# A change to a kernel

A Trainium2 kernel in raw Bass. Each change is traced through the code before it is run; then its result is given, and at the end why.

## The kernel

This version passes the check below. Parts that the changes do not touch are left out, as marked.

~~~python
import concourse.bass as bass
from concourse import mybir
from contextlib import ExitStack
F32 = mybir.dt.float32
I32 = mybir.dt.int32
BF16 = mybir.dt.bfloat16
ALU = mybir.AluOpType
ACT = mybir.ActivationFunctionType
AX = mybir.AxisListType
P = 128
D = 256
KB = D // P
UNROLL = 2
G = 4
CH = 7
GS = 7
SLOTS = 3
# ... lines 18 to 21 left out
PW = 16
RSQRT_SEED = 1597463007.0
ROOT = 16.0
def hold(eng, sem, value, passed):
    base = 0
    if type(sem) is Running:
        sem, base = sem.sem, sem.base
    if type(value) is int:
        if value > 0:
            eng.wait_ge(sem, base + value)
    else:
        eng.wait_ge(sem, value + base)
        eng.sem_inc(passed, 1)
class Running:
    def __init__(self, sem):
        self.sem, self.base = sem, 0
class At:
# ... lines 39 to 54 left out
    def use(self):
        return self.turn * (self.unroll // 2) + self.s // 2
    def alive(self, count):
        return type(self.n) is not int or 0 <= self.n < count
# ... lines 59 to 64 left out
class Chain:
    def __init__(self, eng, sem):
        self.eng, self.sem, self.n = eng, sem, 0
# ... lines 68 to 71 left out
    def go(self, ins):
        self.n += 1
        ins.then_inc(self.sem, 1)
        return self.n
    def need(self, n):
        self.eng.wait_ge(self.sem, n)
# ... lines 78 to 85 left out
def rsqrt(nc, link, y, v, a, times=1.0):
    V = nc.vector
# ... lines 88 to 106 left out
    V = nc.vector
# ... lines 108 to 126 left out
    V = nc.vector
# ... lines 128 to 139 left out
    V = nc.vector
# ... lines 141 to 151 left out
def gnn_program(nc, x, src, dst, edge_weight, W1, a_src1, a_dst1, b1, W2, a_src2, a_dst2, b2,
                Wq, Wk, Wv, WL, bL, mag_w, mag_b, attn_w, W6, b6, W7, b7, Wp, bp, out):
    N, E = x.shape[0], src.shape[0]
    NC = -(-E // (P * CH))
    T = NC * CH
    EP = T * P
    HQ = 4
    NS = T // GS
    SE = GS * P
    OOB = N + 4096
    NG = T // G
    U = -(-N // (G * P))
    UPART = (N - (U - 1) * G * P) // G
    NCOL = G * U
    assert ROOT * ROOT == D
    assert NCOL <= 512 and N % G == 0 and T % G == 0 and T % GS == 0
    def dram(name, shape):
        return nc.dram_tensor(name, shape, F32, kind="Internal").ap()
# ... lines 170 to 179 left out
    PLACE = nc.dram_tensor("PLACE", (N, PW), I32, kind="Internal").ap()
    DSTF = dram("DSTF", (T, P))
    CONT = dram("CONT", (T, P))
    PEN = dram("PEN", (EP + P,))
    ctx = ExitStack()
    with ctx:
        def sb(name, shape, dt=F32, on=ctx):
            return on.enter_context(nc.sbuf_tensor(name, shape, dt))
        ident = sb("ident", [P, P])
        last_row = sb("last_row", [P, P])
        dst_col = sb("dst_col", [P, T])
        ew = sb("ew", [P, T])
        norm = sb("norm", [P, T])
        index = sb("index", [P, T, 10], I32)
# ... lines 194 to 215 left out
        dst_before = sb("dst_before", [P, T])
        t7_const = sb("t7_const", [P, D])
        hl_score = sb("hl_score", [P, T])
        def running(name, count=2):
            return [Running(ctx.enter_context(nc.semaphore(f"{name}{i}"))) for i in range(count)]
# ... lines 221 to 227 stand in the diff
            def __enter__(self):
                Phase.count += 1
                self.tag = f"_{Phase.count}"
                self.st = ExitStack()
# ... lines 232 to 235 left out
            def sem(self, name):
                s = self.st.enter_context(nc.semaphore(name + self.tag))
                self.sems.append(s)
                return s
            def slots(self, name, n):
                return [self.sem(f"{name}{k}") for k in range(n)]
            def sb(self, name, shape, dt=F32):
                return sb(name + self.tag, shape, dt, self.st)
            def ps(self, name, shape, dt=F32):
                return self.st.enter_context(nc.psum_tensor(name + self.tag, shape, dt))
# ... lines 246 to 253 left out
        with Phase() as ph:
# ... lines 255 to 274 left out
            with nc.Block() as block:
# ... lines 276 to 291 left out
                def _(sp):
# ... lines 293 to 335 left out
                    sp.dma_start(PEN[EP:EP + P].rearrange("(a n) -> a n", a=1), pen[0:1, 0, :]).then_inc(s_dr, 16)
                    sp.wait_ge(s_dr, 48 * NB + 16)
                @block.gpsimd
                def _(pool):
# ... lines 340 to 349 left out
                    nc.gpsimd.memset(ident[:, :], 0.0).then_inc(s_id, 1)
                    nc.gpsimd.memset(last_row[:, :], 0.0).then_inc(s_id, 1)
                    pool.wait_ge(s_id, 2)
                    nc.gpsimd.affine_select(out=ident[:, :], in_=ident[:, :], compare_op=ALU.not_equal, fill=1.0,
                                            base=0, pattern=[[-1, P]], channel_multiplier=1).then_inc(s_id, 1)
# ... lines 355 to 392 left out
                def _(dve):
                    link = Chain(dve, s_ch)
                    V = nc.vector
                    dve.wait_ge(s_ids, counted["ids"])
# ... lines 397 to 426 left out
                    for w, a, b in ((w1, av[0], av[1]), (w2, av[2], av[3])):
                        for off, vec in ((D, a), (D + 4, b)):
                            for k in range(KB):
                                link(V.tensor_tensor(prod[:, k, :], w[:, k, 0:D], vec[:, :], ALU.mult))
                                link(V.tensor_reduce(w[:, k, off:off + 4],
                                                     prod[:, k, :].rearrange("p (h c) -> p h c", h=4),
                                                     axis=AX.X, op=ALU.add))
# ... lines 434 to 454 left out
                    link(V.tensor_scalar(place_ix[:, :, 1], tmp[:, :], float(PW), None, ALU.mult))
                    link(V.tensor_tensor(tmp[:, :], dst_col[:, :], next_col[:, :], ALU.is_equal))
                    link(V.scalar_tensor_tensor(index[:, :, 2], tmp[:, :], float(OOB), dst_col[:, :],
# ... lines 458 to 463 left out
                    link(V.tensor_tensor(cont[:, 1:T], dst_col[:, 1:T], tmp[:, 0:T - 1], ALU.is_equal))
# ... lines 465 to 468 left out
                    link(V.tensor_tensor(pen[:, :, 1:P], rows[1][:, :, 1:P], rows[1][:, :, 0:P - 1], ALU.is_equal))
                    link(V.tensor_copy(pen[:, :, 0], rows[0][:, :, 0]))
                    link(V.tensor_scalar(pen[:, :, :], pen[:, :, :], -1.0, BIG, ALU.add, ALU.mult))
                    dve.sem_inc(s_cont, 1)
# ... lines 473 to 492 stand in the diff
            t7_out = ph.sem("t7_out")
# ... lines 494 to 560 stand in the diff
            xin = ph.sb("xin", [P, 4, G, D])
            x1 = ph.sb("x1", [P, 4, G, D])
            h1 = ph.sb("h1", [P, G, D])
            h2 = ph.sb("h2", [P, 2, G, D])
            f1o = ph.sb("f1o", [P, 2, G, F1W])
# ... lines 566 to 570 left out
            sq = ph.sb("sq", [P, G, D])
            ho = ph.sb("ho", [P, 2, G, F2W])
            x3o = ph.sb("x3o", [P, 2, G, D])
            oo = ph.sb("oo", [P, 2, G, D])
# ... lines 575 to 578 left out
            n2, em, th = ph.sb("n2", [P, 2, G]), ph.sb("em", [P, 2, G]), ph.sb("th", [P, G])
            fac, un, unc = ph.sb("fac", [P, 2, G]), ph.sb("un", [P, G]), ph.sb("unc", [P, G])
            ga, gb, gc = ph.sb("ga", [P, G]), ph.sb("gb", [P, G]), ph.sb("gc", [P, G])
            warm = ph.sb("warm", [P, 1])
            share = -(-T // U)
            assert T % share == 0
# ... lines 585 to 590 stand in the diff
            f1_out, f2_out, h2_out = ph.slots("f1_out", 2), ph.slots("f2_out", 2), ph.slots("h2_out", 2)
# ... lines 592 to 598 stand in the diff
                np_ = UPART if at.n == U - 1 else P
                return (table[at.n * G * P:at.n * G * P + G * np_, :].rearrange("(p r) w -> p (r w)", r=G), np_)
            def flat(t, slot, np_):
                return t[0:np_, slot, :, :].rearrange("p r w -> p (r w)")
            def wide(row, w, r):
# ... lines 604 to 608 left out
            READ = {"b": s["f2_h"], "a": s["f1_h"], "c": s["hr_h"]}
            def turns_before(at, stage):
                if type(at.n) is not int:
                    return at.n * 6 + 2 * (TURN.index(stage) - sum(TURN_LAG.values()))
                stages = [(m, TURN_LAG[k]) for m in range(at.n) for k in TURN]
                stages += [(at.n, TURN_LAG[k]) for k in TURN[:TURN.index(stage)]]
# ... lines 615 to 622 left out
            with nc.Block() as block:
                @block.sync
                def _(sp):
# ... lines 626 to 632 left out
                    def unit(at):
# ... lines 634 to 637 left out
                        if j.alive(U):
# ... lines 639 to 641 left out
                            sp.dma_start(view, flat(f1o, j.slot, np_)).then_inc(f1_out[j.slot], 16)
                        j = at.back(6)
                        if j.alive(U):
                            view, np_ = rows_of(HL, j)
                            hold(sp, s["ho"], j.n + 1, ps)
                            sp.dma_start(view, flat(ho, j.slot, np_)).then_inc(hl_out[j.slot], 16)
                            view, np_ = rows_of(out, j)
                            hold(sp, s["oo"], j.n + 1, ps)
                            sp.dma_start(view, flat(oo, j.slot, np_)).then_inc(o_out[j.slot], 16)
# ... lines 651 to 675 left out
                    for k in range(2):
                        sp.wait_ge(xd_out[k], 16 * ((T // share + 1 - k) // 2))
# ... lines 678 to 681 left out
                def _(pool):
                    pp = ph.passed["pool"]
                    nc.gpsimd.memset(f1o[:, :, :, :], 0.0)
                    nc.gpsimd.memset(ho[:, :, :, 258:F2W], 1.0)
                    nc.gpsimd.iota(low_i[:, :], [[1, 1]], base=N - P, channel_multiplier=1)
                    nc.gpsimd.memset(warm[:, :], 0.0).then_inc(s["pad"], 1)
                    pool.wait_ge(s["pad"], 1)
                    bound = pool.to_reg(N * PW - 1)
                    cells = PLACE.rearrange("n (w a) -> (n w) a", a=1)
                    last_node = pool.to_reg(N - 1)
                    def fetch_targets(n):
                        if n < T // share:
                            hold(pool, xd_out[n % 2], 16 * (n // 2), pp)
                            for t in range(share):
                                tile = n * share + t
                                nc.gpsimd.indirect_dma_start(
# ... lines 698 to 716 stand in the diff
                @block.tensor
                def _(pe):
                    pp = ph.passed["pe"]
                    def turn_half(rows_t, q, turns):
                        bank = tp[q]
                        hold(pe, s["t_h"], turns + (q - 1), pp)
                        for r in range(2):
                            for k in range(KB):
                                last = nc.tensor.transpose(bank[:, 2 * r + k, :],
                                                           rows_t[:, 2 * q + r, k * P:(k + 1) * P], ident[:, :])
                        last.then_inc(s["tp_h"], 1)
                    def multiply_half(at, stage, q, turns, lhs, w, sem, bias=None):
# ... lines 729 to 731 left out
                        for r in range(2):
                            for k in range(KB):
                                last = nc.tensor.matmul(mm[PAIR[stage, q]][:, r, 0:F2W], lhs[:, q, 2 * r + k, :],
# ... lines 735 to 764 left out
                def _(act):
                    pa = ph.passed["act"]
                    act.wait_ge(s["pad"], 1)
                    nc.scalar.activation(warm[:, :], warm[:, :], ACT.Exp).then_inc(s["warm"], 1)
                    act.wait_ge(s["warm"], 1)
                    def copy_turned(at, stage, j, k, halves=(0, 1)):
                        hold(act, s[f"mm{stage}_h"], j.n * 2, pa)
                        for q in halves:
                            hold(act, s["tp_h"], turns_before(at, stage) + (q + 1), pa)
                            nc.scalar.activation(tt[k][:, q, :, :], tp[q][:, :, :], ACT.Copy).then_inc(s["t_h"], 1)
                    def unit(at):
# ... lines 776 to 788 left out
                        if d.alive(U):
                            hold(act, s["ho"], d.n - 1, pa)
                            hold(act, s["x3"], d.n - 1, pa)
                            for q in range(2):
                                hold(act, s["mmc_h"], d.n * 2 + (q + 1), pa)
                                nc.scalar.activation(hr[:, d.slot, 2 * q:2 * q + 2, :], mm[PAIR["c", q]][:, :, 0:F2W],
                                                     ACT.Copy).then_inc(s["hr_h"], 1)
# ... lines 796 to 802 left out
                        if e.alive(U):
                            hold(act, s["unc"], e.n + 1, pa)
                            nc.scalar.activation(th[:, :], unc[:, :], ACT.Tanh).then_inc(s["tanh"], 1)
                        if z.alive(U):
                            hold(act, s["zm"], z.n + 1, pa)
                            nc.scalar.activation(zm[:, :, :], zm[:, :, :], ACT.Exp, scale=-1.0).then_inc(s["exp"], 1)
# ... lines 809 to 816 left out
                        if d.alive(U):
# ... lines 818 to 823 left out
                            nc.scalar.activation(em[:, d.slot, :], em[:, d.slot, :], ACT.Exp, scale=-1.0)\
                                .then_inc(s["sq"], 1)
                        if c.alive(U):
                            copy_turned(at, "c", c, 2)
                        if e.alive(U):
# ... lines 829 to 832 left out
                            last.then_inc(s["ho"], 1)
                    pipeline(act, U, 5, unit, 4)
                @block.vector
                def _(dve):
# ... lines 837 to 880 left out
                    def unit(at):
                        a, z, b, c, d, e, f = (at.back(k) for k in range(7))
                        link.restart()
                        if f.alive(U):
                            hold(dve, s["x3"], f.n + 1, pv)
                            hold(dve, o_out[f.slot], 16 * f.use, pv)
                            V.tensor_tensor(oo[:, f.slot, :, :], x3o[:, f.slot, :, :], wide(gcn_const, D, G),
                                            ALU.add).then_inc(s["oo"], 1)
                        if at.back(-1).alive(U):
                            x_stats(at.back(-1))
                        if e.alive(U):
# ... lines 892 to 897 left out
                            last.then_inc(s["x3"], 1)
# ... lines 899 to 930 left out
                            dve.sem_inc(s["unc"], 1)
# ... lines 932 to 937 left out
                    V.tensor_copy(low_f[:, :], low_i[:, :]).then_inc(s["low"], 1)
# ... lines 939 to 941 left out
        class EdgePass(Phase):
# ... lines 943 to 953 left out
                self.warm = self.sb("warm", [P, 1])
# ... lines 955 to 961 left out
            def step(self, *names):
                for k in names:
                    self.done[k] = self.sem(k)
# ... lines 965 to 985 left out
            def gather(self, pool, at, k, bound, free, count):
                pp, (table, col) = self.passed["pool"], self.gathers[k]
                hold(pool, free, count, pp)
                for t in range(G):
                    tile = at.n * G + t
                    nc.gpsimd.indirect_dma_start(
                        out=self.got[k][:, at.slot, t, :], out_offset=None, in_=table,
                        in_offset=bass.IndirectOffsetOnAxis(ap=index[:, tile, col:col + 1], axis=0),
                        bounds_check=bound[k], oob_is_err=False).then_inc(self.got_in[k][at.slot].sem, 16)
            def gathered(self, eng, at, k, passed):
                hold(eng, self.got_in[k][at.slot], 16 * G * (at.use + 1), passed)
            def scatter_rows(self, pool, at, bound):
# ... lines 998 to 1000 left out
                for t in range(G):
                    tile = at.n * G + t
                    nc.gpsimd.indirect_dma_start(
                        out=self.out, in_=self.put[:, at.slot, t, :], in_offset=None,
                        out_offset=bass.IndirectOffsetOnAxis(ap=index[:, tile, 2:3], axis=0),
                        bounds_check=bound, oob_is_err=False).then_inc(self.put_out[at.slot].sem, 16)
# ... lines 1007 to 1030 left out
            def accumulate(self, pe, at, t):
# ... lines 1032 to 1042 left out
                before = self.rows[:, sl, t - 1, :] if t else self.rows[:, 1 - sl, G - 1, :]
# ... lines 1044 to 1064 left out
        def edge_rows(table, n, tiles=G):
            first = table.shape[0] - EP
            return table[bass.ds(n * (tiles * P) + first, tiles * P), :].rearrange("(t p) w -> p t w", p=P)
        class SoftPass(Phase):
            def __init__(self, heads, kinds, width, src, dst, out):
                self.kinds, self.h, self.width, self.src, self.dst, self.out = kinds, heads, width, src, dst, out
            def __enter__(self):
                Phase.__enter__(self)
                H = self.h
# ... lines 1074 to 1083 left out
                    self.aim = self.sb("aim", [P, SLOTS, GS, self.dst[0].shape[1]])
# ... lines 1085 to 1089 left out
                self.warm = self.sb("warm", [P, 1])
                self.acc = [self.ps(f"acc{k}", [P, 512]) for k in range(2)]
                self.turned = self.ps("turned", [P, 1024])
                self.back = self.ps("back", [P, GS + 1, H])
# ... lines 1094 to 1100 left out
            def step(self, *names):
                for k in names:
                    self.done[k] = self.sem(k)
# ... lines 1104 to 1116 left out
            def start_pool(self, pool):
# ... lines 1118 to 1120 left out
                nc.gpsimd.memset(self.warm[:, :], 0.0).then_inc(self.done["start"], 1)
                pool.wait_ge(self.done["start"], 1)
            def start_act(self, act):
                act.wait_ge(self.done["start"], 1)
                nc.scalar.activation(self.warm[:, :], self.warm[:, :], ACT.Exp).then_inc(self.done["warm"], 1)
                act.wait_ge(self.done["warm"], 1)
# ... lines 1127 to 1130 left out
            def gather(self, pool, n, k, bound, free, count):
# ... lines 1132 to 1136 left out
                for t in range(GS):
                    nc.gpsimd.indirect_dma_start(
                        out=buf[:, n % SLOTS, t, :], out_offset=None, in_=table,
                        in_offset=bass.IndirectOffsetOnAxis(ap=index[:, n * GS + t, col:col + 1], axis=0),
                        bounds_check=bound[k], oob_is_err=False).then_inc(arrived[n % SLOTS].sem, 16)
# ... lines 1142 to 1163 left out
            def end_stores(self, sp, *stored):
                for group in (self.put_out, *stored):
                    for k in range(2):
                        sp.wait_ge(group[k], 16 * ((NS + 1 - k) // 2))
            def gat_scores(self, dve, link, n, own):
                V, H = nc.vector, self.h
                self.gathered(dve, n)
                s, g = n % SLOTS, self.got[:, n % SLOTS, :, :]
                aim = self.aim[:, s, :, own:own + 2 * H]
# ... lines 1173 to 1179 left out
            def turn_scores(self, pe, n):
# ... lines 1181 to 1184 left out
                last.then_inc(self.done["turned"], 1)
# ... lines 1186 to 1207 left out
            def differences(self, dve, n):
                V, H, K = nc.vector, self.h, self.kinds
# ... lines 1210 to 1217 left out
            def carried(self, dve, n):
# ... lines 1219 to 1223 left out
                V, H, before = nc.vector, self.h, self.rows[:, 1 - n % 2, GS - 1, :]
# ... lines 1225 to 1268 left out
            def gat_output(self, dve, link, n, o, den, own=None):
                V, H = nc.vector, self.h
# ... lines 1271 to 1280 left out
                no = link.go(last)
                link.need(nd)
                link(V.reciprocal(den, den))
                link.need(no)
# ... lines 1285 to 1289 left out
        def within(n):
            return 0 <= n < NS
        def every(depth, body):
            for n in range(NS + depth):
                body(n)
# ... lines 1295 to 1301 stand in the diff
            den = ph.sb("den", [P, GS, HQ])
            gt = ph.sb("gt", [P, 2, KB, P])
# ... lines 1304 to 1309 stand in the diff
                    ph.start_pool(pool)
                    bound = [pool.to_reg(N - 1), pool.to_reg(N - 1)]
                    def group(n):
                        if within(n):
                            ph.gather(pool, n, 0, bound, d["acc"], (n - 2) * GS)
                            ph.gather(pool, n, 1, bound, d["own"], n - 2)
                    every(0, group)
                @block.sync
# ... lines 1318 to 1323 stand in the diff
                        if within(n):
                            ph.control(sp, n)
                        j = n - 4
                        if within(j):
                            ph.store(sp, j, F2, ph.put[:, j % 2, :, :], d["put"], (j + 1) * GS, ph.put_out)
                    every(4, group)
                    ph.end_stores(sp)
                @block.vector
                def _(dve):
# ... lines 1333 to 1345 stand in the diff
                            ph.select(dve, b).then_inc(d["msg"], 1)
                        if within(c):
                            hold(dve, d["exp"], c + 1, None)
                            for k in PIECES:
                                last = V.scalar_tensor_tensor(o[:, c % SLOTS, k, :], zm[:, k, :], -1.0,
                                                              o[:, c % SLOTS, k, :], ALU.add, ALU.max)
                            last.then_inc(d["g"], 1)
                        if within(b):
                            hold(dve, d["tp"], (b - 2) * GS, None)
                            for k in PIECES:
                                last = V.tensor_tensor(by_head(o[:, b % SLOTS, k, :], HQ),
                                                       by_head(ph.aim[:, b % SLOTS, k, 0:D], HQ),
                                                       per_head(ph.w_own(b)[:, k, :], D // HQ), ALU.mult)
                            last.then_inc(d["own"], 1)
                        if within(a):
                            ph.segment_most(dve, link, a)
                        if within(x):
                            hold(dve, d["crow"], x + 1 if x == NS - 1 else x + 2, None)
                            hold(dve, d["own"], x + 1, None)
                            ph.gat_output(dve, link, x, o[:, x % SLOTS, :, :], den[:, :, :]).then_inc(d["x"], 1)
                        if within(a):
                            ph.differences(dve, a)
                    every(3, group)
                    link.restart()
                    link(V.tensor_scalar(norm[:, :], norm[:, :], 1e-12, None, ALU.add))
                    take(rsqrt(nc, link, ra[:, :], norm[:, :], rb[:, :]))
# ... lines 1372 to 1377 stand in the diff
                            ph.turn_scores(pe, a)
                        for t in range(GS + 2):
                            if within(b) and t < GS:
                                ph.accumulate(pe, b, t)
                            if within(a) and t == 3:
                                ph.turn_back(pe, a)
                            if within(c) and 1 <= t <= GS:
# ... lines 1385 to 1387 left out
                                hold(pe, d["gt"], m - 1, None)
                                turn(nc, o[:, c % SLOTS, t - 1, :], tp[m % 2]).then_inc(d["tp"], 1)
                            if within(c) and t >= 2:
                                m = c * GS + (t - 2)
                                hold(pe, d["gt"], m + 1, None)
                                hold(pe, d["put"], m, None)
                                nc.tensor.matmul(mm[:, 0:F2W], gt[:, m % 2, 0, :], w2[:, 0, :], start=True, stop=False)
                                nc.tensor.matmul(mm[:, 0:D], ones3[:, :], b2_parts[:, :], start=False, stop=False)
                                nc.tensor.matmul(mm[:, 0:F2W], gt[:, m % 2, 1, :], w2[:, 1, :], start=False, stop=True)\
                                    .then_inc(d["mm"], 1)
                    every(3, group)
                @block.scalar
                def _(act):
                    ph.start_act(act)
                    def group(n):
# ... lines 1403 to 1405 left out
                        for t in range(GS + 2):
                            if within(b) and t < GS:
                                ph.take_rows(act, b, t)
                            if within(c) and 1 <= t <= GS:
# ... lines 1410 to 1412 left out
                                nc.scalar.activation(gt[:, m % 2, :, :], tp[m % 2][:, :, :], ACT.Copy).then_inc(d["gt"], 1)
# ... lines 1414 to 1420 left out
                            if within(x) and t == 6:
                                hold(act, d["x"], x + 1, None)
                                hold(act, d["g"], x, None)
                                nc.scalar.activation(zm[:, :, :], o[:, x % SLOTS, :, :], ACT.Relu, scale=-1.0)\
                                    .then_inc(d["neg"], 1)
                                hold(act, d["neg"], x + 1, None)
                                nc.scalar.activation(zm[:, :, :], zm[:, :, :], ACT.Exp, scale=-1.0)\
                                    .then_inc(d["exp"], 1)
                    every(3, group)
        with SoftPass(HQ, 2, D + HQ, (F2, 7), (F2.rearrange("n (q w) -> (n q) w", w=8), 6), H2) as ph:
# ... lines 1431 to 1433 left out
            x1 = ph.sb("x1", [P, 2, GS, D])
# ... lines 1435 to 1439 left out
            gt = ph.sb("gt", [P, 2, KB, P])
            qo = ph.sb("qo", [P, 2, GS, D])
            tp = [ph.ps(f"tp{k}", [P, KB, P]) for k in range(2)]
            qm = ph.ps("qm", [P, D])
            with nc.Block() as block:
                @block.gpsimd
                def _(pool):
                    ph.start_pool(pool)
                    bound = [pool.to_reg(N + EP - 1), pool.to_reg((N + EP) * 33 - 1)]
# ... lines 1449 to 1475 left out
                def _(dve):
# ... lines 1477 to 1479 left out
                    def group(n):
# ... lines 1481 to 1500 left out
                        if within(x):
                            for k in PIECES:
                                last = V.tensor_tensor(row[:, k, :], row[:, k, :], xe[:, k, :], ALU.add)
                            last.then_inc(d["x1"], 1)
# ... lines 1505 to 1514 left out
                def _(pe):
                    def group(n):
# ... lines 1517 to 1519 left out
                        for t in range(GS + 2):
# ... lines 1521 to 1524 left out
                            if within(e) and 1 <= t <= GS:
# ... lines 1526 to 1528 left out
                                turn(nc, ph.put[:, e % 2, t - 1, :], tp[m % 2]).then_inc(d["tp"], 1)
                            if within(e) and t >= 2:
# ... lines 1531 to 1533 left out
                                product(qm[:, :], gt[:, m % 2, :, :], wq).then_inc(d["qm"], 1)
                    every(4, group)
                @block.scalar
                def _(act):
                    ph.start_act(act)
                    def group(n):
# ... lines 1540 to 1551 left out
                        for t in range(GS + 2):
                            if within(b) and t < GS:
                                ph.take_rows(act, b, t)
                            if within(e) and 1 <= t <= GS:
# ... lines 1556 to 1558 left out
                                nc.scalar.activation(gt[:, m % 2, :, :], tp[m % 2][:, :, :], ACT.Copy).then_inc(d["gt"], 1)
# ... lines 1560 to 1567 left out
        with EdgePass(D + NH, [(H2, 7), (Q2, 8)], HL) as ph:
# ... lines 1569 to 1583 left out
            sq = ph.sb("sq", [P, G, D])
            em, n2, fac = ph.sb("em", [P, 2, G]), ph.sb("n2", [P, 2, G]), ph.sb("fac", [P, G])
# ... lines 1586 to 1588 left out
            tp = [ph.ps(f"tp{k}", [P, KB, P]) for k in range(2)]
            kv = [ph.ps(f"kv{k}", [P, 2 * D]) for k in range(2)]
            tp3 = ph.ps("tp3", [P, KB, P])
            mm = ph.ps("mm", [P, 512])
            xe_in, x2_out = ph.slots("xe_in", 2), ph.slots("x2_out", 2)
            with nc.Block() as block:
                @block.gpsimd
                def _(pool):
                    ph.start_pool(pool)
                    bound = [pool.to_reg(table.shape[0] - 1) for table, col in ph.gathers]
# ... lines 1599 to 1780 left out
        with SoftPass(1, 1, 259, (HL, 7), None, X3) as ph:
# ... lines 1782 to 1786 left out
            sq = ph.sb("sq", [P, GS, D])
            den, n2, th = ph.sb("den", [P, GS]), ph.sb("n2", [P, 2, GS]), ph.sb("th", [P, GS])
            var, ra, rt = ph.sb("var", [P, GS]), ph.sb("ra", [P, GS]), ph.sb("rt", [P, GS])
            unc = ph.sb("unc", [P, GS])
            ga, gb, gc = ph.sb("ga", [P, GS]), ph.sb("gb", [P, GS]), ph.sb("gc", [P, GS])
            he_in, xe_in = ph.sem("he_in"), ph.sem("xe_in")
            TB = T // 2
# ... lines 1794 to 1797 left out
            sums = ph.sb("sums", [TB, 2, 2])
# ... lines 1799 to 1819 left out
                V.tensor_copy(sums[:, 1, :], fill[:, :, 0]).then_inc(d["tile_sums"], 1)
# ... lines 1821 to 1836 left out
                pe.wait_ge(d["tile_sums"], 1)
# ... lines 1838 to 1851 left out
            with nc.Block() as block:
                @block.gpsimd
                def _(pool):
                    ph.start_pool(pool)
                    bound = [pool.to_reg(N + EP - 1)]
# ... lines 1857 to 1919 left out
                            V.tensor_tensor(unc[:, :], var[:, :], rt[:, :], ALU.mult).then_inc(d["unc"], 1)
# ... lines 1921 to 1982 left out
        class TurnedPass(Phase):
# ... lines 1984 to 1999 left out
            def step(self, *names):
                for k in names:
                    self.done[k] = self.sem(k)
# ... lines 2003 to 2006 left out
            def gather(self, pool, at, bound, free, count):
                hold(pool, free, count, self.passed["pool"])
                for t in range(G):
                    tile = at.n * G + t
                    nc.gpsimd.indirect_dma_start(
                        out=self.got[:, at.slot, t, :], out_offset=None, in_=self.table,
                        in_offset=bass.IndirectOffsetOnAxis(ap=index[:, tile, self.col:self.col + 1], axis=0),
                        bounds_check=bound, oob_is_err=False).then_inc(self.got_in[at.slot].sem, 16)
            def gathered(self, eng, at, passed):
                hold(eng, self.got_in[at.slot], 16 * G * (at.use + 1), passed)
            def select(self, dve, at):
# ... lines 2018 to 2022 left out
                for t in range(G):
                    col = bass.ds(at.n * G + t, 1)
# ... lines 2025 to 2038 left out
            def carry_on(self, dve, at, t):
# ... lines 2040 to 2043 left out
                for k in range(KB):
                    before = (self.agg[:, sl, k, t * P - 1:t * P] if t else
# ... lines 2046 to 2058 left out
        with TurnedPass(X3, 7, T7) as ph:
# ... lines 2060 to 2068 left out
            with nc.Block() as block:
                @block.gpsimd
                def _(pool):
                    nc.gpsimd.memset(ph.agg[:, :, :, :], 0.0).then_inc(d["start"], 1)
                    bound = pool.to_reg(ph.table.shape[0] - 1)
# ... lines 2074 to 2287 left out
~~~

## The check

Each version is built for the chip and then run in the instruction-level simulator with its race detector on. The run must end, and the outputs must be finite and agree with the reference within bounds. A version can fail by a data race, a semaphore race, a deadlock, NaN or inf, wrong values, a read of memory that it has not written, or a refusal by the build. The simulator fills memory that was never written with NaN and refuses most reads of bytes that still belong to an earlier tile. The race detector takes semaphore waits and drains, with what follows from them, as order. Queue order serves between TensorE's matmuls and transposes, except in the row-tile case below; on another engine it does not order a compute instruction's write after an earlier compute instruction's read, whatever the distance. It also counts as data races, when nothing orders them, two engines on one PSUM bank and 32-partition quadrant, reads included; two matmuls from different row tiles of one tiling mode into one bank and quadrant; and two Pool instructions in which different Q7 cores both read or both write the same 16 partitions, the cores being counted from each operand's start partition. A wait on an engine's compute instruction covers its earlier compute instructions. Most reads of SBUF or PSUM bytes last written under another tensor's name are refused, padding included.

## Change 1, to the kernel above

~~~diff
--- before.py
+++ after.py
@@ -221,7 +221,7 @@
         gathered_in = [running("gathered_a", SLOTS), running("gathered_b", SLOTS)]
         scattered_out = running("scattered")
         xd_in = running("xd_in")
-        placed = ctx.enter_context(nc.semaphore("placed"))
+        placed = [ctx.enter_context(nc.semaphore(f"placed{k}")) for k in range(2)]
         place_in = ctx.enter_context(nc.semaphore("place_in"))
         class Phase:
             count = 0
@@ -473,20 +473,19 @@
         NP_ = next(k for k in range(P, 0, -1) if N % k == 0)
         NJ = N // NP_
         deg_stack = ExitStack()
-        deg = sb("deg", [P, NCOL, 2], on=deg_stack)
+        deg = sb("deg", [P, NCOL], on=deg_stack)
         with Phase() as ph:
             iota_i = ph.sb("iota_i", [P, NCOL if NCOL > P else P], I32)
             iota_f = ph.sb("iota_f", [P, NCOL if NCOL > P else P])
             ids = ph.sb("ids", [P, T], I32)
             bits = ph.sb("bits", [P, T], I32)
             high = ph.sb("high", [P, T], I32)
-            lo_f = [ph.sb(f"lo_f{k}", [P, T]) for k in range(2)]
-            hi_f = [ph.sb(f"hi_f{k}", [P, T]) for k in range(2)]
-            hot_lo = ph.sb("hot_lo", [P, 2, G, 2, P])
-            hot_hi = ph.sb("hot_hi", [P, 2, G, 2, NCOL])
-            ps_deg = [ph.ps(f"ps_deg{k}", [P, NCOL]) for k in range(2)]
+            lo_f = ph.sb("lo_f", [P, T])
+            hi_f = ph.sb("hi_f", [P, T])
+            hot_lo = ph.sb("hot_lo", [P, 2, G, P])
+            hot_hi = ph.sb("hot_hi", [P, 2, G, NCOL])
+            ps_deg = ph.ps("ps_deg", [P, NCOL])
             own_row = ph.sb("own_row", [NP_, NJ, PW], I32)
-            edge_row = ph.sb("edge_row", [P, T, PW], I32)
             place_out = ph.sem("place_out")
             s_iota, s_ch = ph.sem("s_iota"), ph.sem("s_ch")
             hots_ready, hots_used = ph.sem("hots_ready"), ph.sem("hots_used")
@@ -494,67 +493,52 @@
             with nc.Block() as block:
                 @block.sync
                 def _(sp):
-                    sp.wait_ge(s_iota, 3)
+                    sp.wait_ge(s_iota, 2)
                     sp.dma_start(PLACE.rearrange("(p j) w -> p (j w)", p=NP_),
                                  own_row[:, :, :].rearrange("p j w -> p (j w)")).then_inc(place_out, 16)
                     sp.dma_start(T7[0:P, :], t7_const[:, :]).then_inc(t7_out, 16)
                     sp.wait_ge(t7_out, 16)
+                    sp.wait_ge(place_out, 16)
                 @block.gpsimd
                 def _(pool):
                     nc.gpsimd.iota(iota_i[:, :], [[1, iota_i.shape[1]]], base=0, channel_multiplier=0)\
                         .then_inc(s_iota, 1)
                     nc.gpsimd.iota(own_row[:, :, :], [[1, NJ], [0, PW]], base=0, channel_multiplier=NJ)\
                         .then_inc(s_iota, 1)
-                    nc.gpsimd.iota(edge_row[:, :, :], [[P, T], [0, PW]], base=N, channel_multiplier=1)\
-                        .then_inc(s_iota, 1)
-                    bound = pool.to_reg(N - 1)
-                    pool.wait_ge(s_iota, 3)
-                    pool.wait_ge(place_out, 16)
-                    for t in range(T):
-                        nc.gpsimd.indirect_dma_start(
-                            out=PLACE, in_=edge_row[:, t, :], in_offset=None,
-                            out_offset=bass.IndirectOffsetOnAxis(ap=index[:, t, 2:3], axis=0),
-                            bounds_check=bound, oob_is_err=False).then_inc(placed, 16)
-                    pool.wait_ge(placed, 16 * T)
+                    pool.wait_ge(s_iota, 2)
                 @block.vector
                 def _(dve):
                     link = Chain(dve, s_ch)
                     V = nc.vector
                     dve.wait_ge(s_iota, 1)
                     link(V.tensor_copy(iota_f[:, :], iota_i[:, :]))
-                    for k, nodes in ((0, 0), (1, 1)):
-                        link(V.tensor_scalar(ids[:, :], index[:, :, nodes], 2, 127,
-                                             ALU.logical_shift_right, ALU.bitwise_and))
-                        link(V.tensor_copy(lo_f[k][:, :], ids[:, :]))
-                        link(V.tensor_scalar(ids[:, :], index[:, :, nodes], 9, 2,
-                                             ALU.logical_shift_right, ALU.logical_shift_left))
-                        link(V.tensor_scalar(bits[:, :], index[:, :, nodes], 3, None, ALU.bitwise_and))
-                        link(V.tensor_tensor(high[:, :], ids[:, :], bits[:, :], ALU.bitwise_or))
-                        link(V.tensor_copy(hi_f[k][:, :], high[:, :]))
+                    link(V.tensor_scalar(ids[:, :], index[:, :, 0], 2, 127, ALU.logical_shift_right, ALU.bitwise_and))
+                    link(V.tensor_copy(lo_f[:, :], ids[:, :]))
+                    link(V.tensor_scalar(ids[:, :], index[:, :, 0], 9, 2, ALU.logical_shift_right,
+                                         ALU.logical_shift_left))
+                    link(V.tensor_scalar(bits[:, :], index[:, :, 0], 3, None, ALU.bitwise_and))
+                    link(V.tensor_tensor(high[:, :], ids[:, :], bits[:, :], ALU.bitwise_or))
+                    link(V.tensor_copy(hi_f[:, :], high[:, :]))
                     def group(at):
                         hold(dve, hots_used, at.n - 1, ph.passed["dve"])
                         for t in range(G):
-                            col = bass.ds(at.n * G + t, 1)
-                            for k in range(2):
-                                V.tensor_scalar(hot_lo[:, at.slot, t, k, :], iota_f[:, 0:P], lo_f[k][:, col],
-                                                ew[:, col], ALU.is_equal, ALU.mult)
-                                last = V.tensor_scalar(hot_hi[:, at.slot, t, k, :], iota_f[:, 0:NCOL],
-                                                       hi_f[k][:, col], None, ALU.is_equal)
+                            col = at.n * G + t
+                            V.tensor_scalar(hot_lo[:, at.slot, t, :], iota_f[:, 0:P], lo_f[:, col:col + 1],
+                                            ew[:, col:col + 1], ALU.is_equal, ALU.mult)
+                            last = V.tensor_scalar(hot_hi[:, at.slot, t, :], iota_f[:, 0:NCOL], hi_f[:, col:col + 1],
+                                                   None, ALU.is_equal)
                         last.then_inc(hots_ready, 1)
                     pipeline(dve, NG, 0, group)
                     dve.wait_ge(hots_used, NG)
-                    for k in range(2):
-                        link(V.tensor_copy(deg[:, :, k], ps_deg[k][:, :]))
+                    link(V.tensor_copy(deg[:, :], ps_deg[:, :]))
                 @block.tensor
                 def _(pe):
                     def group(at):
                         hold(pe, hots_ready, at.n + 1, ph.passed["pe"])
                         for t in range(G):
-                            first = type(at.n) is int and at.n + t == 0
-                            end = type(at.n) is int and at.n * G + t == T - 1
-                            for k in range(2):
-                                last = nc.tensor.matmul(ps_deg[k][:, :], hot_lo[:, at.slot, t, k, :],
-                                                        hot_hi[:, at.slot, t, k, :], start=first, stop=end)
+                            tile = at.n * G + t
+                            last = nc.tensor.matmul(ps_deg[:, :], hot_lo[:, at.slot, t, :], hot_hi[:, at.slot, t, :],
+                                                    start=(tile == 0), stop=(tile == T - 1))
                         last.then_inc(hots_used, 1)
                     pipeline(pe, NG, 0, group)
         with Phase() as ph:
@@ -585,6 +569,7 @@
             xd = ph.sb("xd", [P, 2, share, D])
             xd_out = ph.slots("xd_out", 2)
             low_i, low_f = ph.sb("low_i", [P, 1], I32), ph.sb("low_f", [P, 1])
+            edge_row = ph.sb("edge_row", [P, 2, GS, PW], I32)
             tp = [ph.ps(f"tp{k}", [P, 4, P]) for k in range(2)]
             mm = [ph.ps(f"mm{k}", [P, 2, 512]) for k in range(3)]
             x_in = ph.slots("x_in", 4)
@@ -592,7 +577,7 @@
             hl_out, x3_out, o_out = ph.slots("hl_out", 2), ph.slots("x3_out", 2), ph.slots("o_out", 2)
             s = {k: ph.sem(k) for k in (
                 "ch", "deg", "stats", "h1_h", "h2", "zm", "exp", "g", "tp_h", "t_h", "mma_h", "mmb_h", "mmc_h",
-                "f1_h", "f2_h", "hr_h", "em", "sq", "x1", "unc", "tanh", "x3", "ho", "oo", "warm", "pad", "low")}
+                "f1_h", "f2_h", "hr_h", "em", "sq", "x1", "unc", "tanh", "x3", "ho", "oo", "warm", "pad", "low", "edge")}
             def rows_of(table, at):
                 if type(at.n) is not int:
                     return table[bass.ds(at.n * (G * P), G * P), :].rearrange("(p r) w -> p (r w)", r=G), P
@@ -698,19 +683,37 @@
                                     out=xd[:, n % 2, t, :], out_offset=None, in_=x,
                                     in_offset=bass.IndirectOffsetOnAxis(ap=index[:, tile, 1:2], axis=0),
                                     bounds_check=last_node, oob_is_err=False).then_inc(xd_in[n % 2].sem, 16)
+                    look = 3
+                    assert NS + -(-T // look) <= U
+                    def scatter_places(n):
+                        hold(pool, placed[n % 2], 16 * GS * (n // 2), pp)
+                        nc.gpsimd.iota(edge_row[:, n % 2, :, :], [[P, GS], [0, PW]], base=N + n * SE,
+                                       channel_multiplier=1).then_inc(s["edge"], 1)
+                        pool.wait_ge(s["edge"], n + 1)
+                        for t in range(GS):
+                            tile = n * GS + t
+                            nc.gpsimd.indirect_dma_start(
+                                out=PLACE, in_=edge_row[:, n % 2, t, :], in_offset=None,
+                                out_offset=bass.IndirectOffsetOnAxis(ap=index[:, tile, 2:3], axis=0),
+                                bounds_check=last_node, oob_is_err=False).then_inc(placed[n % 2], 16)
                     def find_places(n):
-                        for t in range(n * share, min((n + 1) * share, T)):
+                        if n == 0:
+                            for k in range(2):
+                                pool.wait_ge(placed[k], 16 * GS * ((NS + 1 - k) // 2))
+                        for t in range(n * look, min((n + 1) * look, T)):
                             for k in range(2):
                                 nc.gpsimd.indirect_dma_start(
                                     out=place[:, t, k:k + 1], out_offset=None, in_=cells,
                                     in_offset=bass.IndirectOffsetOnAxis(ap=place_ix[:, t, k:k + 1], axis=0),
                                     bounds_check=bound, oob_is_err=False).then_inc(place_in, 16)
                     def unit(at):
-                        if at.alive(U):
-                            hold(pool, f1_out[at.slot], 16 * at.use, pp)
-                            nc.gpsimd.tensor_copy(f1o[:, at.slot, :, 264:266], deg[:, bass.ds(at.n * G, G), :])\
-                                .then_inc(s["deg"], 1)
-                        find_places(at.n)
+                        hold(pool, f1_out[at.slot], 16 * at.use, pp)
+                        nc.gpsimd.tensor_copy(f1o[:, at.slot, :, 264], deg[:, at.n * G:(at.n + 1) * G])\
+                            .then_inc(s["deg"], 1)
+                        if at.n < NS:
+                            scatter_places(at.n)
+                        else:
+                            find_places(at.n - NS)
                         fetch_targets(at.n)
                     unrolled(pool, U, 0, unit)
                     pool.wait_ge(place_in, 32 * T)
@@ -1295,7 +1298,8 @@
         def by_head(a, h):
             return a.rearrange("p t (h c) -> p t h c", h=h)
         with SoftPass(HQ, 2, D + HQ, (F1, 0), (F1, 1), F2) as ph:
-            ph.step("own", "x", "neg", "exp", "g", "tp", "gt", "mm")
+            ph.step("own", "x", "neg", "exp", "g", "tp", "gt", "mm", "ew_turned", "sums", "sums_turned", "tile_sums",
+                    "carry_turned", "ends", "ends_turned", "tile_ends", "end_turned", "filled", "filled_turned")
             d = ph.done
             o = ph.sb("o", [P, SLOTS, GS, D])
             zm = ph.sb("zm", [P, GS, D])
@@ -1304,6 +1308,87 @@
             tp = [ph.ps(f"tp{k}", [P, KB, P]) for k in range(2)]
             mm = ph.ps("mm", [P, 512])
             ra, rb = ph.sb("ra", [P, T]), ph.sb("rb", [P, T])
+            TB = T // 2
+            assert T % 2 == 0 and TB <= P
+            deg_in = ph.sb("deg_in", [P, T])
+            same = ph.sb("same", [TB, 2, 2, P])
+            total = ph.sb("total", [TB, 2, P])
+            ends = ph.sb("ends", [TB, 2, P])
+            pair = ph.sb("pair", [TB, 2, 2])
+            pair_row = ph.sb("pair_row", [1, 2, T])
+            tile_row = ph.sb("tile_row", [1, T + 1])
+            into = ph.sb("into", [TB, 2])
+            same_in = ph.sem("same_in")
+            wide_ps = ph.turned[:, 0:512]
+            small_ps = ph.turned[:, 512:1024]
+            def incoming_totals(dve, link):
+                V = nc.vector
+                before, after = same[:, 0, :, :], same[:, 1, :, :]
+                def across(sums, turned, over, back, forward):
+                    dve.wait_ge(d[turned], 1)
+                    link(V.tensor_copy(pair_row[:, :, :].rearrange("a s t -> a (s t)"), small_ps[0:1, 0:2 * T]))
+                    out = tile_row[:, 1:T + 1] if forward else tile_row[:, 0:T][:, ::-1]
+                    step = 1 if forward else -1
+                    V.tensor_tensor_scan(out, pair_row[:, 0, ::step], pair_row[:, 1, ::step], 0.0, ALU.mult, ALU.add)\
+                        .then_inc(d[over], 1)
+                    dve.wait_ge(d[back], 1)
+                    link(V.tensor_copy(into[:, :], small_ps[0:TB, 0:2]))
+                dve.wait_ge(same_in, 32)
+                link(V.tensor_scalar(same[:, :, :, :], same[:, :, :, :], -1.0, None, ALU.is_ge))
+                V.tensor_reduce(pair[:, 0, :], before, axis=AX.X, op=ALU.min)
+                link(V.memset(tile_row[:, 0:1], 0.0))
+                dve.wait_ge(d["ew_turned"], 1)
+                for k in range(2):
+                    n = link.go(V.tensor_tensor_scan(total[:, k, :], before[:, k, :], wide_ps[0:TB, k * 256:k * 256 + P],
+                                                     0.0, ALU.mult, ALU.add))
+                link.need(n)
+                V.tensor_copy(pair[:, 1, :], total[:, :, P - 1]).then_inc(d["sums"], 1)
+                across("sums", "sums_turned", "tile_sums", "carry_turned", True)
+                for k in range(2):
+                    n = link.go(V.tensor_tensor_scan(total[:, k, :], before[:, k, :], wide_ps[0:TB, k * 256:k * 256 + P],
+                                                     into[:, k:k + 1], ALU.mult, ALU.add))
+                V.tensor_reduce(pair[:, 0, :], after, axis=AX.X, op=ALU.min)
+                link(V.memset(tile_row[:, T:T + 1], 0.0))
+                link(V.tensor_scalar(ends[:, :, :], after, -1.0, 1.0, ALU.mult, ALU.add))
+                link.need(n)
+                link(V.tensor_tensor(ends[:, :, :], ends[:, :, :], total[:, :, :], ALU.mult))
+                for k in range(2):
+                    n = link.go(V.tensor_tensor_scan(total[:, k, ::-1], after[:, k, ::-1], ends[:, k, ::-1], 0.0,
+                                                     ALU.mult, ALU.add))
+                link.need(n)
+                V.tensor_copy(pair[:, 1, :], total[:, :, 0]).then_inc(d["ends"], 1)
+                across("ends", "ends_turned", "tile_ends", "end_turned", False)
+                for k in range(2):
+                    last = V.tensor_tensor_scan(total[:, k, ::-1], after[:, k, ::-1], ends[:, k, ::-1], into[:, k:k + 1],
+                                                ALU.mult, ALU.add)
+                last.then_inc(d["filled"], 1)
+                dve.wait_ge(d["filled_turned"], 1)
+                link(V.tensor_copy(deg_in[:, :], wide_ps[:, 0:T]))
+            def turn_for_totals(pe):
+                def turn_pairs(ready, turned):
+                    pe.wait_ge(d[ready], 1)
+                    for c in range(2):
+                        for k in range(2):
+                            last = nc.tensor.transpose(small_ps[0:1, c * T + k * TB:c * T + (k + 1) * TB],
+                                                       pair[:, c, k:k + 1], ident[0:TB, 0:TB])
+                    last.then_inc(d[turned], 1)
+                def turn_carry(ready, turned, first):
+                    pe.wait_ge(d[ready], 1)
+                    for k in range(2):
+                        last = nc.tensor.transpose(small_ps[0:TB, k:k + 1],
+                                                   tile_row[:, first + k * TB:first + (k + 1) * TB], ident[0:1, 0:1])
+                    last.then_inc(d[turned], 1)
+                for k in range(2):
+                    last = nc.tensor.transpose(wide_ps[0:TB, k * 256:k * 256 + P], ew[:, k * TB:(k + 1) * TB], ident[:, :])
+                last.then_inc(d["ew_turned"], 1)
+                turn_pairs("sums", "sums_turned")
+                turn_carry("tile_sums", "carry_turned", 0)
+                turn_pairs("ends", "ends_turned")
+                turn_carry("tile_ends", "end_turned", 1)
+                pe.wait_ge(d["filled"], 1)
+                for k in range(2):
+                    last = nc.tensor.transpose(wide_ps[:, k * TB:(k + 1) * TB], total[:, k, :], ident[0:TB, 0:TB])
+                last.then_inc(d["filled_turned"], 1)
             with nc.Block() as block:
                 @block.gpsimd
                 def _(pool):
@@ -1318,6 +1403,9 @@
                 def _(sp):
                     def group(n):
                         if n == 0:
+                            for k in range(2):
+                                sp.dma_start(same[:, k, :, :], PEN[k:EP + k].rearrange("(b i p) -> i b p", b=2, p=P))\
+                                    .then_inc(same_in, 16)
                             ph.penalties(sp, 0)
                         if within(n + 1):
                             ph.penalties(sp, n + 1)
@@ -1333,13 +1421,14 @@
                     link = Chain(dve, d["ch"])
                     V = nc.vector
                     ph.start_dve(dve, link)
+                    incoming_totals(dve, link)
                     def group(n):
                         link.restart()
                         a, b, x, c = n, n - 1, n - 2, n - 3
                         if within(a):
                             ph.gat_scores(dve, link, a, D)
                             V.tensor_tensor(norm[:, a * GS:(a + 1) * GS], ph.got[:, a % SLOTS, :, 264],
-                                            ph.aim[:, a % SLOTS, :, 265], ALU.mult)
+                                            deg_in[:, a * GS:(a + 1) * GS], ALU.mult)
                         if within(b):
                             ph.carried(dve, b)
                             ph.gat_message(dve, b)
@@ -1372,6 +1461,7 @@
                     link(V.tensor_tensor(norm[:, :], ra[:, :], ew[:, :], ALU.mult))
                 @block.tensor
                 def _(pe):
+                    turn_for_totals(pe)
                     def group(n):
                         a, b, c = n, n - 1, n - 3
                         if within(a):
~~~

### Trace

1. The hunks, in order.
- `placed` becomes two semaphores.
- The first phase loses the second index of `deg`, `lo_f`, `hi_f`, `hot_lo`, `hot_hi` and `ps_deg`, and loses `edge_row`.
- Its blocks: SP waits for 2 iotas and then for `place_out`; Pool loses the scatter into PLACE; DVE and PE use plain integer slices.
- The node phase gains `edge_row` [P,2,GS,PW], semaphore `edge`, `scatter_places`, a new `find_places` and a one-column copy of `deg`.
- The first SoftPass gains 11 steps, `same_in`, eight buffers, views of `ph.turned`, `incoming_totals` and `turn_for_totals`.
- SP loads `same`; DVE and PE call the new functions; `norm` reads `deg_in`, not `aim[..., 265]`.

2. Sizes. N and E are not printed. N=20000, E=10000 serve as trial numbers: NC=12, T=84, NS=12, NG=21, U=40, NCOL=160, TB=42, share=3. Then `assert NS + -(-T // look) <= U` reads 12+28<=40 and holds exactly. T=84 is even, and T % 4 and T % 7 are both 0.

3. First phase, SP and Pool. PLACE used to be initialised, waited for by Pool, and scattered into. Now SP issues the store and ends with `sp.wait_ge(place_out, 16)`, so the store has landed before the phase ends. `s_iota` gets two increments; SP and Pool wait for 2, and DVE waits for 1, the first iota of one in-order queue. No wait for 3 remains.

4. First phase, DVE and PE. `hold(dve, hots_used, at.n - 1, ...)` guards two slots: n=0 and 1 are free, n=2 waits for 1, n=20 waits for 19. `ps_deg` takes 160*4=640 bytes, one bank. The start flag is at tile 0 and the stop flag at 83; only one group is open in that bank. `deg[p, hi]` holds the source sum alone, from `index[:, :, 0]`. Question: is `at.n` an int inside `pipeline`? The old lines allowed for a register (`type(at.n) is int`, `bass.ds`), and the new `tile == 0` and `col:col + 1` want an int. The body of `pipeline` is left out, so this stays a residual risk and not a finding.

5. Node phase, scatter. `unrolled(pool, U, 0, unit)` ran `range(n * share, ...)` before, so `at.n` is an int there, and depth 0 makes `alive` redundant. n=0: no wait, iota into slot 0, `edge` reaches 1, wait 1, then 7 DMAs add 112 to `placed[0]`. n=1 uses slot 1. n=2 waits `placed[0]` >= 112, which only all seven DMAs of n=0 can reach, so the iota's overwrite is ordered after those reads. n=11 waits `placed[1]` >= 16*7*5=560, exactly the total of its five predecessors. The Trainium skill's DMA page warns that two in-flight DMAs sharing a semaphore make intermediate counts meaningless; every wait here is for the whole outstanding total.

6. Scatter values. Old row (t,p) held N+128t+p. The new base N+896n with pattern 128 over seven tiles gives the same. The bound `last_node` equals the old N-1, and index column 2 is unchanged.

7. Finding places. `find_places(0)` runs at at.n=12, after the last scatter. It waits 112*((13-k)//2): 672 for each k, six groups each, the full total. Calls 0 to 27 cover 84 tiles with two DMAs each, so `place_in` reaches 32*84 as the final wait asks. Pool's new waits depend only on its own DMAs; no cycle forms.

8. Column 264 of `f1o` is written by Pool from `deg` [P,4]; both shapes are [P,4], SBUF only, legal for Pool. Column 265 keeps the memset's zero, so F1 is still fully written. The node phase gains 896 bytes and `deg` gives back 640; that is small.

9. SoftPass input. `PEN[k:EP + k]` viewed as "(b i p) -> i b p" is [42,2,128], matching `same[:, k, :, :]`. PEN has EP+P elements and its tail was written in phase one. Two DMAs raise `same_in` to 32 and DVE waits for 32. `is_ge -1.0` maps 0 to 1 and a large negative to 0.

10. PE shapes. `ew[:, 0:42]` and `ew[:, 42:84]` turn into [42,128] at columns 0 and 256 of bank half 0. `pair[:, c, k:k+1]` [42,1] turns into [1,42]; `tile_row[:, ...]` [1,42] turns into [42,1] with `ident[0:1, 0:1]`; `total[:, k, :]` turns into [128,42]. All operands start at partition 0, so no other row tile is involved. All are fp32, and the halves at 0 and 512 are separate 2 KiB banks. `turned` was already allocated, so PSUM does not grow.

11. Does PE ever write a bank that DVE is reading? PE writes wide, `ew_turned`, DVE reads. PE writes small only after `sums`; DVE reads it only after `sums_turned`. `tile_sums` comes from the scan after the linked copy of small; PE then rewrites small; DVE reads after `carry_turned`. `ends` follows both wide scans through `link.need(n)`. The last write to wide waits for `filled`, and DVE reads after `filled_turned`. Next, `turn_scores` writes `turned`: its wait is left out, but it needs scores that DVE makes in `gat_scores`, after the linked `deg_in` copy. That closes on the printed order.

12. WAR on DVE, where queue order does not suffice. `pair[:, 0, :]` is rewritten after `sums_turned`, so PE's read is over. `pair_row` is rewritten in the second `across`; its earlier reader, the first scan, is covered by `tile_sums` -> PE -> `carry_turned`. `tile_row[:, T]` is cleared after that same wait, so it follows the forward scan. `into` is rewritten after `link.need(n)`. `total` is overwritten four ways: after `sums_turned`; after the linked product; after `ends_turned` for its one-column reader; nothing later. The unlinked `tensor_reduce` calls are covered by the later increments of `sums` and `ends`.

13. Instruction legality. The scan has at most one PSUM tensor input (`wide_ps`), as the Trainium skill's PSUM page demands for VectorE. The AP initial `into[:, k:k+1]` starts at partition 0 like the rest. Reversed slices are ordinary negative steps; whether earlier code builds them is left out.

14. Arithmetic. Forward: state = before*state + ew, seeded by `tile_row[t]`, the end of tile t-1. The min over `before` is 1 only when the whole tile continues, so the tile carry is right. Backward: `ends` keeps the total at each segment's last edge and the reverse scan spreads it; seed `tile_row[t+1]` is the first value of the next tile, and 0 for the last. Example, one segment over tiles 3 and 4: the forward pass at tile 4 adds tile 3's part, the end gives the sum, and tile 3 has min 1 and value 0, so it takes tile 4's first value. The final turn puts edge (t,p) at `deg_in[p, t]`, the incoming sum that `aim[..., 265]` carried, given equal targets adjacent, as PEN assumes. Source degree 264 times this equals the old product.

15. New SBUF in this phase is about 336+2048+1024+1024+1100=5.5 KB; the total cannot be formed. Names and semaphores: about a dozen new ones, which fit unless the unseen phase is crowded.

16. Weighing. No fault is found in printed lines. The riskiest new access is the reuse of `ph.turned` by PE and DVE, closed by `filled_turned` and the linked `deg_in` copy. The residue is `pipeline` giving ints and space. The forecast is a pass.

Verdict before the run: it passes the check (chance of passing: 80 in 100).

### Result

The version passed the check. It also gave the right result on a Trainium2 chip.

## Why change 1 passed

A near version failed with a semaphore race:

~~~text
SemaphoreRace: Pool (I-2972) waits for semaphore $110 placed >= 112, which can be met by Pool (I-2948) (incremented it to 16), Pool (I-2949) (incremented it to 32), Pool (I-2950) (incremented it to 48), Pool (I-2951) (incremented it to 64), Pool (I-2952) (incremented it to 80), Pool (I-2953) (incremented it to 96), Pool (I-2954) (incremented it to 112) and also by Pool (I-2960) (incremented it to 128), Pool (I-2961) (incremented it to 144), Pool (I-2962) (incremented it to 160), Pool (I-2963) (incremented it to 176), Pool (I-2964) (incremented it to 192), Pool (I-2965) (incremented it to 208), Pool (I-2966) (incremented it to 224): on hardware the wait may pass after either.
~~~

From that version to this one:

~~~diff
--- before.py
+++ after.py
@@ -222,5 +222,5 @@
         scattered_out = running("scattered")
         xd_in = running("xd_in")
-        placed = ctx.enter_context(nc.semaphore("placed"))
+        placed = [ctx.enter_context(nc.semaphore(f"placed{k}")) for k in range(2)]
         place_in = ctx.enter_context(nc.semaphore("place_in"))
         class Phase:
@@ -687,5 +687,5 @@
                     assert NS + -(-T // look) <= U
                     def scatter_places(n):
-                        hold(pool, placed, 16 * GS * (n - 1), pp)
+                        hold(pool, placed[n % 2], 16 * GS * (n // 2), pp)
                         nc.gpsimd.iota(edge_row[:, n % 2, :, :], [[P, GS], [0, PW]], base=N + n * SE,
                                        channel_multiplier=1).then_inc(s["edge"], 1)
@@ -696,8 +696,9 @@
                                 out=PLACE, in_=edge_row[:, n % 2, t, :], in_offset=None,
                                 out_offset=bass.IndirectOffsetOnAxis(ap=index[:, tile, 2:3], axis=0),
-                                bounds_check=last_node, oob_is_err=False).then_inc(placed, 16)
+                                bounds_check=last_node, oob_is_err=False).then_inc(placed[n % 2], 16)
                     def find_places(n):
                         if n == 0:
-                            pool.wait_ge(placed, 16 * T)
+                            for k in range(2):
+                                pool.wait_ge(placed[k], 16 * GS * ((NS + 1 - k) // 2))
                         for t in range(n * look, min((n + 1) * look, T)):
                             for k in range(2):
~~~

The easiest place to break was the wait in `scatter_places` before the iota rewrites `edge_row[:, n % 2, :, :]`. Seven earlier DMAs may still be reading that slot.

The near version counted every scatter on one `placed` and waited for `16 * GS * (n - 1)`. At n=2 that is 112, while the scatters of n=0 and n=1 are both in flight. The message names that value: `placed >= 112` can be met by I-2948 to I-2954 (16 to 112), likely n=0, and also by I-2960 to I-2966 (128 to 224), likely n=1. A count of 112 therefore does not show that n=0 has finished.

Here `placed[n % 2]` gives each slot its own count. At n=2 only the seven DMAs of n=0 have been issued on `placed[0]`, and the wait for `16 * GS * (n // 2)` = 112 needs all of them. Every later wait likewise asks for everything issued on its semaphore. `find_places` waits for both full totals.

The rule stands in the message. The Trainium skill's DMA page gives it as well: two DMAs in flight on one semaphore can satisfy a count before the earlier one has landed, so each in-flight slot needs its own. What the near version does on a chip was not run.

The trace in hindsight. Step 5 decided it: it took n=2 and n=11 by hand and tied each wait to the whole total on its semaphore.

Step 7's "Pool's new waits depend only on its own DMAs" is false: `pool.wait_ge(s["edge"], n + 1)` waits for Pool's iota. Step 12's "overwritten four ways" is false: `total` is written four times, so overwritten three times. Steps 1, 3 and 4 call the changed block the first phase, which is false: it is the second `with Phase() as ph:`, and the first is the one that writes PEN, as step 9 says. Step 16's riskiest access was `ph.turned`; the near version broke at `placed`.

Step 2's sizes are guesses. Steps 4 (`pipeline`), 11 (`turn_scores`), 12 (the body of link) and 13 (reversed slices) lean on left-out lines. The result settles step 4's integers, step 13's slices and step 15's space for the tested build.

To carry over. When DMA batches alternate between two buffer slots, check that each reuse wait asks for every increment issued so far on its semaphore, except those ordered after the increments it counts. A wait for part of a shared count, with the other slot's DMAs in flight and not so ordered, fails that; one semaphore per slot, with each wait for the whole total on it, passes.
